# A change to a kernel

A Trainium2 kernel in Tile for eight cores. Each change is traced through the code before it is run; then its result is given, and at the end why.

## The inputs

From the reference program:

~~~python
kernel_name = 'mk_prb_d1_jaxref_r4_faa65b'
~~~

The reference program's inputs, by name, type and shape, before any split over the cores:

~~~text
L0_attn_x: bfloat16 [16, 512, 256]
L0_attn_Wq: bfloat16 [512, 256]
L0_attn_Wkv_down: bfloat16 [64, 256]
L0_attn_Wk_up: bfloat16 [512, 64]
L0_attn_Wv_up: bfloat16 [512, 64]
L0_attn_Wo: bfloat16 [256, 512]
L0_ffn_w_gate: bfloat16 [704, 256]
L0_ffn_w_up: bfloat16 [704, 256]
L0_ffn_w_down: bfloat16 [256, 704]
~~~

## The kernel

This version passes the check below.

~~~python
import concourse.bass as bass
from concourse import mybir
from concourse.kernels.custom_comms.mesh import tile_mesh_allgather_device
from concourse.libnrt import PhysicalAddress, get_dma_mask_from_physical, logical_to_physical_core_id
F32 = mybir.dt.float32
F16 = mybir.dt.float16
BF = mybir.dt.bfloat16
I32 = mybir.dt.int32
U16 = mybir.dt.uint16
A = mybir.AluOpType
AF = mybir.ActivationFunctionType
X = mybir.AxisListType.X
ALL = ("core_a", "core_b", "hbm")
GROUPS = [list(range(8))]
NT = 8
NH = 16
P1 = 3
ET = mybir.EngineType
MANUAL = {ET.SP}
STARTUP = {ET.PE, ET.DVE, ET.Activation}
MIDDLE = {ET.SP}
POST = {ET.SP}
NORM_ON_ACT = range(8)
def input_shard_spec():
    return {
        "L0_attn_x": (ALL, None, None),
        "L0_ffn_w_gate": (("core_a", "core_b"), "hbm"),
        "L0_ffn_w_up": (("core_a", "core_b"), "hbm"),
        "L0_ffn_w_down": (ALL, None),
    }
def gather_on_rank0(tc, cc, recv, out, mine):
    for arm in tc.SwitchCoreId([mybir.EngineType.Pool]):
        me = arm.logical % 8
        phys = [logical_to_physical_core_id(arm.logical - me + r, arm.node_id_4, trn_type="TRN2") for r in range(8)]
        masks = [get_dma_mask_from_physical(p, phys[0]) for p in phys]
        to = PhysicalAddress.from_phys(phys[0])
        cc.remote_dma(out[:, me], mine, remote_sem=recv, pid=to.pnc, routing_id=to.rid, dma_engine_mask=masks[me])
        if me == 0:
            cc.wait_inc(recv, sum(m.bit_count() for m in masks), acquire=[out])
def v16(ap):
    return ap.rearrange("p (b j) -> p b j", j=16)
def ajb(ap):
    return ap.rearrange("p (a j b) -> p a j b", a=4, j=16)
def bc(ap):
    return ap.rearrange("p (a b) -> p a b", a=4)[:, :, None, :].to_broadcast([128, 4, 16, 11])
MAGIC = 1.5 * 2.0**22
S14 = 2.0**14
def fp4_round(nc, y):
    yu = y.bitcast(U16)
    nc.vector.tensor_scalar(yu, yu, 255, None, A.add)
    nc.vector.tensor_scalar(yu, yu, 0xFE00, None, A.bitwise_and)
def fp4_exponent(nc, y, e):
    nc.vector.tensor_scalar(e.bitcast(I32), y.bitcast(I32), 0x7F800000, None, A.bitwise_and)
    nc.vector.tensor_scalar(e, e, 1.0, MAGIC, A.max, A.mult)
def fp4_grid(nc, y, e, y3, out, scale_bc):
    nc.gpsimd.tensor_tensor(y, y, e, A.add)
    nc.gpsimd.tensor_tensor(y, y, e, A.subtract)
    return nc.gpsimd.tensor_tensor(out, y3, scale_bc, A.mult)
def kernel(tc, ins, outs):
    nc = tc.nc
    out = outs[0]
    x = ins["L0_attn_x"]
    with (
        tc.sbuf_pool(name="const", bufs=1) as cp,
        tc.sbuf_pool(name="work", bufs=2) as wp,
        tc.sbuf_pool(name="pexp", bufs=3) as ep,
        tc.psum_pool(name="psA", bufs=2) as pA,
        tc.psum_pool(name="psB", bufs=3) as pB,
        tc.psum_pool(name="psC", bufs=3) as pC,
        tc.manual_schedule(engines=MANUAL),
    ):
        due, clock = [], [0]
        def later(n, f, *a):
            due.append((clock[0] + n, f, a))
        def tick():
            now = [d for d in due if d[0] <= clock[0]]
            due[:] = [d for d in due if d[0] > clock[0]]
            for _, f, a in now:
                f(*a)
            clock[0] += 1
        warm = cp.tile([128, 512], BF, name="warm")
        nc.vector.memset(warm[:], 0.0)
        neg = cp.tile([1, 512], F16, name="neg")
        nc.vector.memset(neg[:], -1.0)
        LT = [cp.tile([128, 1024], F16, name=f"LT{i}") for i in range(2)]
        QA = [cp.tile([128, 8, 512], F16, name=f"QA{i}") for i in range(2)]
        LR = [slice(0, 64), slice(64, 128)]
        ZR = [slice(64, 128), slice(0, 64)]
        OR = [slice(64, 65), slice(0, 1)]
        wz = warm[:].bitcast(F16)
        for i, eng in enumerate((nc.vector, nc.gpsimd)):
            eng.memset(LT[i][ZR[i], :], 0.0)
            eng.memset(QA[i][ZR[i], 0:1, :], 0.0)
        def neg_rows():
            for i in range(2):
                nc.sync.dma_start(
                    out=LT[i][OR[i], :].rearrange("p (a n) -> p a n", a=2),
                    in_=neg[:, None, :].to_broadcast([1, 2, 512]),
                )
        def zero_qa(g, n):
            for i in range(2):
                nc.sync.dma_start(out=QA[i][ZR[i], g : g + n, :], in_=wz[ZR[i], None, :].to_broadcast([64, n, 512]))
        xb = cp.tile([128, NT, 256], BF, name="xb")
        xf = x[:, :, :].rearrange("b (t p) d -> p (b t) d", p=128)
        nc.sync.dma_start(out=xb[:, 0:2, :], in_=xf[:, 0:2, :])
        nc.scalar.dma_start(out=xb[:, 2:4, :], in_=xf[:, 2:4, :])
        wkv = cp.tile([64, 256], BF, name="wkv")
        nc.scalar.dma_start(out=wkv[:], in_=ins["L0_attn_Wkv_down"][:, :])
        wk = cp.tile([128, 4, 64], BF, name="wk")
        nc.scalar.dma_start(out=wk[:], in_=ins["L0_attn_Wk_up"][:, :].rearrange("(k p) m -> p k m", p=128))
        wq = cp.tile([128, 4, 256], BF, name="wq")
        nc.scalar.dma_start(out=wq[:], in_=ins["L0_attn_Wq"][:, :].rearrange("(k p) m -> p k m", p=128))
        for i in range(2, 4):
            nc.sync.dma_start(out=xb[:, 2 * i : 2 * i + 2, :], in_=xf[:, 2 * i : 2 * i + 2, :])
        wgu = cp.tile([88, 4, 128], BF, name="wgu")
        nc.sync.dma_start(out=wgu[:, 0:2, :], in_=ins["L0_ffn_w_gate"][:, :].rearrange("(h p) c -> p h c", p=88))
        nc.sync.dma_start(out=wgu[:, 2:4, :], in_=ins["L0_ffn_w_up"][:, :].rearrange("(h p) c -> p h c", p=88))
        wd = cp.tile([32, 704], BF, name="wd")
        nc.sync.dma_start(out=wd[:], in_=ins["L0_ffn_w_down"][:, :])
        neg_rows()
        zero_qa(1, 3)
        wv = cp.tile([128, 4, 64], BF, name="wv")
        nc.sync.dma_start(out=wv[:], in_=ins["L0_attn_Wv_up"][:, :].rearrange("(k p) m -> p k m", p=128))
        wo = cp.tile([128, 2, 512], BF, name="wo")
        nc.sync.dma_start(out=wo[:], in_=ins["L0_attn_Wo"][:, :].rearrange("(k p) m -> p k m", p=128))
        zero_qa(4, 4)
        mhalf = cp.tile([128, 4], F32, name="mhalf")
        nc.vector.memset(mhalf[:], -0.5)
        idf = cp.tile([128, 128], F32, name="idf")
        nc.gpsimd.memset(idf[:], 0.0)
        nc.gpsimd.affine_select(
            out=idf[:], in_=idf[:], compare_op=A.not_equal, fill=1.0, base=0,
            pattern=[[-1, 128]], channel_multiplier=1,
        )
        idh = cp.tile([128, 128], F16, name="idh")
        idb = cp.tile([128, 128], BF, name="idb")
        dummy = cp.tile([128, 4], F32, name="dummy")
        nc.scalar.activation(dummy[:], mhalf[:], AF.Exp)
        Ln = cp.tile([128, NT, 65], F16, name="Ln")
        nc.gpsimd.memset(Ln[:, :, 64:65], 1.0)
        def warm_up(n):
            for _ in range(n):
                pwm = pB.tile([128, 512], F32, name="pwm", tag="B")
                nc.tensor.matmul(pwm[:], warm[:, 0:128], warm[:], start=True, stop=True)
        st = cp.tile([128, NT, 6], F32, name="st")
        mv = cp.tile([128, NT, 2], F32, name="mv")
        rstd = cp.tile([128, NT], F32, name="rstd")
        nmean = cp.tile([128, NT], F32, name="nmean")
        xn = cp.tile([128, NT, 256], F16, name="xn")
        xn32 = cp.tile([128, NT, 256], F32, name="xn32")
        xnT = cp.tile([128, 2, 1024], F16, name="xnT")
        def ln_stats(t0):
            for t in range(t0, t0 + 4):
                nc.vector.bn_stats(st[:, t, :], xb[:, t, :])
                if t > t0:
                    nc.vector.bn_aggr(mv[:, t - 1, :], st[:, t - 1, :])
            nc.vector.bn_aggr(mv[:, t0 + 3, :], st[:, t0 + 3, :])
        def ln_rstd(hb):
            sl = slice(4 * hb, 4 * hb + 4)
            nc.vector.tensor_scalar(rstd[:, sl], mv[:, sl, 1], 1e-5, None, A.add)
            nc.gpsimd.tensor_tensor(rstd[:, sl], rstd[:, sl], mhalf[:], A.pow)
        def ln_xn(t):
            if t >= 4:
                nc.scalar.activation(
                    xn[:, t, :], xb[:, t, :], AF.Identity, bias=nmean[:, t : t + 1], scale=rstd[:, t : t + 1]
                )
                return
            nc.vector.tensor_scalar(xn[:, t, :], xb[:, t, :], mv[:, t, 0:1], rstd[:, t : t + 1], A.subtract, A.mult)
        def ln_nmean(hb):
            sl = slice(4 * hb, 4 * hb + 4)
            nc.vector.scalar_tensor_tensor(nmean[:, sl], mv[:, sl, 0], -1.0, rstd[:, sl], A.mult, A.mult)
        def xn_transpose(hb):
            ts = range(4 * hb, 4 * hb + 4)
            for k in range(2):
                pt = pC.tile([128, 4, 128], F16, name="pt", tag="C")
                for t in ts:
                    nc.tensor.transpose(pt[:, t - 4 * hb, :], xn[:, t, k * 128 : k * 128 + 128], idh[:])
                nc.scalar.copy(xnT[:, k, hb * 512 : hb * 512 + 512], pt[:].rearrange("p a b -> p (a b)"))
        wkvT = cp.tile([128, 2, 128], F16, name="wkvT")
        Mw = cp.tile([128, 2, 4, 128], F16, name="Mw")
        def weights_qk():
            pw = pC.tile([128, 2, 64], BF, name="pw", tag="C")
            for k in range(2):
                nc.tensor.transpose(pw[:, k, :], wkv[:, k * 128 : k * 128 + 128], idb[0:64, 0:64])
            nc.scalar.copy(wkvT[:, :, 0:64], pw[:])
            nc.scalar.copy(wkvT[:, :, 64:128], pw[:])
            for par in range(2):
                pm = pA.tile([128, 2, 4, 64], F32, name="pm", tag="A")
                for mt in range(2):
                    for pr in range(4):
                        nc.tensor.matmul(
                            pm[:, mt, pr, :],
                            wq[64 * par : 64 * par + 64, pr, mt * 128 : mt * 128 + 128],
                            wk[64 * par : 64 * par + 64, pr, :],
                            start=True, stop=True,
                        )
                nc.scalar.mul(Mw[:, :, :, 64 * par : 64 * par + 64], pm[:], 0.125)
        def latents(b):
            tk = slice(b * 512, b * 512 + 512)
            pl = pC.tile([128, 512], F32, name="pl", tag="C")
            for k in range(2):
                nc.tensor.matmul(pl[:], wkvT[:, k, :], xnT[:, k, tk], start=(k == 0), stop=(k == 1))
            nc.vector.tensor_copy(LT[0][0:64, tk], pl[0:64, :])
            return lambda: nc.scalar.copy(LT[1][64:128, tk], pl[64:128, :])
        def latents_n(b):
            pn = pC.tile([128, 4, 64], F32, name="pn", tag="C")
            for t in range(4):
                for k in range(2):
                    nc.tensor.matmul(
                        pn[:, t, :], xnT[:, k, (4 * b + t) * 128 : (4 * b + t + 1) * 128], wkvT[:, k, 0:64],
                        start=(k == 0), stop=(k == 1),
                    )
            nc.scalar.copy(Ln[:, 4 * b : 4 * b + 4, 0:64], pn[:])
        def queries(g, between=None):
            b, pr = divmod(g, 4)
            pq = pC.tile([128, 512], F32, name="pq", tag="C")
            for k in range(2):
                nc.tensor.matmul(
                    pq[:], Mw[:, k, pr, :], xnT[:, k, b * 512 : b * 512 + 512], start=(k == 0), stop=(k == 1)
                )
            nc.scalar.copy(QA[0][0:64, g, :], pq[0:64, :])
            if between:
                between()
            nc.scalar.copy(QA[1][64:128, g, :], pq[64:128, :])
        wguq = cp.tile([88, 4, 128], F16, name="wguq")
        wdq = cp.tile([32, 704], F16, name="wdq")
        wsend = cp.tile([128, 544], F16, name="wsend")
        wall = cp.tile([128, 8, 544], F16, name="wall")
        nc.gpsimd.memset(wsend[64:128, 512:544], 0.0)
        wspec = {
            "gu": (88, 32, wgu[:].rearrange("p a b -> p (a b)")),
            "d": (32, 44, wd[:]),
        }
        wst = {}
        for tag, (P, NB, _) in wspec.items():
            F = NB * 16
            wst[tag] = [
                cp.tile([P, n], d, name=f"w{i}_{tag}") for i, (n, d) in enumerate(((NB, F32), (NB, F32), (F, F16)))
            ]
        def wq_scale(tag):
            P, NB, w = wspec[tag]
            nc.vector.tensor_reduce(wst[tag][0][:], v16(w), X, A.max, apply_absolute_value=True)
        def wq_inv(tag):
            P, NB, w = wspec[tag]
            am, iv, y = wst[tag]
            nc.vector.tensor_scalar(am[:], am[:], S14 / 6.0, 1e-12 * S14, A.mult, A.max)
            nc.vector.reciprocal(iv[:], am[:])
            nc.gpsimd.tensor_tensor(v16(y[:]), v16(w), iv[:, :, None].to_broadcast([P, NB, 16]), A.mult)
        def wq_round(tag):
            am, _, y = wst[tag]
            fp4_round(nc, y[:])
            if tag == "gu":
                nc.gpsimd.tensor_tensor(
                    v16(wguq[:].rearrange("p a b -> p (a b)")), v16(y[:]),
                    am[:, :, None].to_broadcast([88, 32, 16]), A.mult,
                )
            else:
                nc.vector.tensor_tensor(
                    wdq[:].rearrange("p (a j b) -> p a b j", a=4, j=16),
                    y[:].rearrange("p (a b j) -> p a b j", a=4, j=16),
                    am[:].rearrange("p (a b) -> p a b", a=4)[:, :, :, None].to_broadcast([32, 4, 11, 16]), A.mult,
                )
        def send_gu():
            pg = pC.tile([128, 4, 88], F16, name="pg", tag="C")
            for i in range(4):
                nc.tensor.transpose(pg[:, i, :], wguq[:, i, :], idh[0:88, 0:88])
            nc.vector.tensor_copy(
                wsend[:, 0:352].rearrange("p (m j b) -> p m j b", m=2, j=16),
                pg[:].rearrange("p a b -> p (a b)").rearrange("p (m b j) -> p m j b", m=2, j=16),
            )
        def send_d():
            pd = pC.tile([128, 6, 32], F16, name="pd", tag="C")
            for c in range(6):
                n = 128 if c < 5 else 64
                nc.tensor.transpose(pd[0:n, c, :], wdq[:, c * 128 : c * 128 + n], idh[0:32, 0:32])
            ds = wsend[:, 352:544].rearrange("p (c o) -> p c o", c=6)
            nc.vector.tensor_copy(ds[:, 0:5, :], pd[:, 0:5, :])
            nc.vector.tensor_copy(ds[0:64, 5, :], pd[0:64, 5, :])
            later(1, send_all)
        def send_all():
            tile_mesh_allgather_device(tc, wall[:], wsend[:], "R p f -> S p R f", replica_groups=GROUPS)
        wak = wall[:].rearrange("p (a k) n -> p a k n", k=2)
        def w_up(m, k, hf):
            return wak[:, 2 * hf : 2 * hf + 2, k, 176 * m : 176 * m + 176]
        def w_down(c):
            return wall[:, :, 352 + 32 * c : 384 + 32 * c]
        woT = cp.tile([128, 4, 256], BF, name="woT")
        BT = cp.tile([128, 4, 256], F16, name="BT")
        def weights_vo(step):
            if step == 0:
                pwo = pC.tile([128, 4, 256], BF, name="pwo", tag="C")
                for dt_ in range(4):
                    for ot in range(2):
                        nc.tensor.transpose(
                            pwo[:, dt_, ot * 128 : ot * 128 + 128], wo[:, ot, dt_ * 128 : dt_ * 128 + 128], idb[:]
                        )
                nc.scalar.copy(woT[:], pwo[:])
                return
            half = step - 1
            pb = pC.tile([128, 2, 256], F32, name="pb", tag="C")
            for par in range(2):
                ps = slice(64 * par, 64 * par + 64)
                for i in range(2):
                    pr = 2 * half + i
                    nc.tensor.matmul(pb[ps, i, :], wv[ps, pr, :], woT[ps, pr, :], start=True, stop=True)
            nc.scalar.copy(BT[:, 2 * half : 2 * half + 2, :], pb[:])
        xq = cp.tile([128, NT, 256], F16, name="xq")
        xqT = cp.tile([128, 2, 1024], F16, name="xqT")
        def normal_x(t2):
            for t in (t2, t2 + 1):
                nc.scalar.activation(
                    xn32[:, t, :], xb[:, t, :], AF.Identity, bias=nmean[:, t : t + 1], scale=rstd[:, t : t + 1]
                )
        quant_ops = {}
        fl = "p t (b j) -> p (t b) j"
        def quant_x(t2):
            d3 = xn32[:, t2 : t2 + 2, :].rearrange(fl, j=16)
            am = wp.tile([128, 32], F32, name="am_x", bufs=4)
            nc.vector.tensor_reduce(am[:], d3, X, A.max, apply_absolute_value=True)
            later(1, quant_x1, t2, d3, am)
        def quant_x1(t2, d3, am):
            nc.vector.tensor_scalar(am[:], am[:], 1.0 / 6.0, 1e-12, A.mult, A.max)
            later(1, quant_x2, t2, d3, am)
        def quant_x2(t2, d3, am):
            iv = wp.tile([128, 32], F32, name="iv_x", bufs=4)
            nc.vector.reciprocal(iv[:], am[:])
            y = wp.tile([128, 512], F32, name="y_x", bufs=3)
            nc.gpsimd.tensor_tensor(v16(y[:]), d3, iv[:, :, None].to_broadcast([128, 32, 16]), A.mult)
            later(3, quant_x3, t2, am, y)
        def quant_x3(t2, am, y):
            e = wp.tile([128, 512], F32, name="e_x")
            fp4_exponent(nc, y[:], e[:])
            quant_ops[t2] = fp4_grid(
                nc, y[:], e[:], v16(y[:]), xq[:, t2 : t2 + 2, :].rearrange(fl, j=16),
                am[:, :, None].to_broadcast([128, 32, 16]),
            )
            later(5, xq_transpose, t2)
        def xq_transpose(t2):
            px = pC.tile([128, 2, 2, 128], F16, name="px", tag="C")
            for i in range(2):
                for k in range(2):
                    nc.tensor.transpose(px[:, k, i, :], xq[:, t2 + i, k * 128 : k * 128 + 128], idh[:])
            nc.scalar.copy(xqT[:, :, t2 * 128 : t2 * 128 + 256], px[:].rearrange("p k t c -> p k (t c)"))
        On = cp.tile([128, NT, 512], F16, name="On")
        OT = cp.tile([128, 4, 1024], F16, name="OT")
        mcs, PTs, pos_ = {}, {}, {}
        def head(h):
            g, par = divmod(h, 2)
            return g, par, g // 4, g % 4
        def s_max(h, qt):
            g, par, b, pr = head(h)
            if par == 0 and qt == 0:
                mcs[g] = wp.tile([128, 2, 4], F16, name="mc", bufs=3)
            ps = pB.tile([128, 512], F32, name="ps", tag="B")
            nc.tensor.matmul(
                ps[:], QA[par][:, g, qt:512:4], LT[par][:, b * 512 : b * 512 + 512], start=True, stop=True
            )
            return g, par, qt, ps
        def s_max_reduce(g, par, qt, ps):
            nc.vector.tensor_reduce(mcs[g][:, par, qt : qt + 1], ps[:], X, A.max)
            if qt == 3:
                nc.sync.dma_start(out=QA[par][OR[par], g, :], in_=mcs[g][:, par, :])
        def scores(h, kt):
            g, par, b, pr = head(h)
            if kt == 0:
                PTs[h] = ep.tile([128, 4, 512], F16, name="PT")
            sT = pA.tile([128, 512], F32, name="sT", tag="A")
            ks = slice((4 * b + kt) * 128, (4 * b + kt) * 128 + 128)
            nc.tensor.matmul(sT[:], LT[par][:, ks], QA[par][:, g, :], start=True, stop=True)
            nc.scalar.activation(PTs[h][:, kt, :], sT[:], AF.Exp)
        def av(h, qt):
            g, par, b, pr = head(h)
            if qt == 0:
                pos_[h] = pC.tile([128, 4, 65], F32, name="po", tag="C")
            for kt in range(4):
                nc.tensor.matmul(
                    pos_[h][:, qt, :], PTs[h][:, kt, qt * 128 : qt * 128 + 128], Ln[:, 4 * b + kt, :],
                    start=(kt == 0), stop=(kt == 3),
                )
            if qt == 3:
                rl = wp.tile([128, 4], F32, name="rl", bufs=4)
                nc.vector.reciprocal(rl[:], pos_[h][:, :, 64])
                later(1, norm, h, rl)
        def norm(h, rl):
            g, par, b, pr = head(h)
            po = pos_[h]
            hh = 2 * pr + par
            if h in NORM_ON_ACT:
                for q in range(4):
                    nc.scalar.mul(On[:, 4 * b + q, hh * 64 : hh * 64 + 64], po[:, q, 0:64], rl[:, q : q + 1])
            else:
                nc.vector.tensor_tensor(
                    On[:, 4 * b : 4 * b + 4, hh * 64 : hh * 64 + 64], po[:, :, 0:64],
                    rl[:, :, None].to_broadcast([128, 4, 64]), A.mult,
                )
            if h % 2 == 1:
                later(2, o_transpose, h // 2)
        def o_transpose(g):
            b, pr = divmod(g, 4)
            pot = pC.tile([128, 4, 128], F16, name="pot", tag="C")
            for qt in range(4):
                nc.tensor.transpose(pot[:, qt, :], On[:, 4 * b + qt, pr * 128 : pr * 128 + 128], idh[:])
            nc.scalar.copy(OT[:, pr, b * 512 : b * 512 + 512], pot[:].rearrange("p a b -> p (a b)"))
        def scores2(s, i):
            qh, h = s // 4, 12 + s % 4
            g, par, b, pr = head(h)
            if i == 0:
                PTs[NH + s] = ep.tile([128, 4, 256], F16, name="PT2")
            pool, tag = (pA, "A") if s < 2 or i == 0 else (pB, "B")
            sT = pool.tile([128, 2, 256], F32, name="sT2", tag=tag)
            for k in range(2):
                ks = slice((4 + 2 * i + k) * 128, (4 + 2 * i + k) * 128 + 128)
                nc.tensor.matmul(
                    sT[:, k, :], LT[par][:, ks], QA[par][:, g, 256 * qh : 256 * qh + 256], start=True, stop=True
                )
            nc.scalar.activation(PTs[NH + s][:, 2 * i : 2 * i + 2, :], sT[:], AF.Exp)
        def av2(s, i):
            if i == 0:
                pos_[NH + s] = pC.tile([128, 2, 65], F32, name="po2", tag="C")
            po = pos_[NH + s]
            for kt in range(4):
                nc.tensor.matmul(
                    po[:, i, :], PTs[NH + s][:, kt, i * 128 : i * 128 + 128], Ln[:, 4 + kt, :],
                    start=(kt == 0), stop=(kt == 3),
                )
            if i == 1:
                rl = wp.tile([128, 2], F32, name="rl2", bufs=4)
                nc.vector.reciprocal(rl[:], po[:, :, 64])
                norm2(s, rl)
        def norm2(s, rl):
            qh, hh_ = s // 4, 4 + s % 4
            po = pos_[NH + s]
            t0 = 4 + 2 * qh
            if s < 0:
                for q in range(2):
                    nc.scalar.mul(On[:, t0 + q, hh_ * 64 : hh_ * 64 + 64], po[:, q, 0:64], rl[:, q : q + 1])
            else:
                nc.vector.tensor_tensor(
                    On[:, t0 : t0 + 2, hh_ * 64 : hh_ * 64 + 64], po[:, :, 0:64],
                    rl[:, :, None].to_broadcast([128, 2, 64]), A.mult,
                )
            if s % 2 == 1:
                later(1, o_transpose2, 2 + s % 4 // 2, qh)
        def o_transpose2(pr, qh):
            t0 = 4 + 2 * qh
            pot = pC.tile([128, 2, 128], F16, name="pot2", tag="C")
            for q in range(2):
                nc.tensor.transpose(pot[:, q, :], On[:, t0 + q, pr * 128 : pr * 128 + 128], idh[:])
            nc.scalar.copy(OT[:, pr, t0 * 128 : t0 * 128 + 256], pot[:].rearrange("p a b -> p (a b)"))
            if pr == 3:
                later(1, attn_out, 4, range(4))
                later(1, attn_out, 5, range(4))
                later(1, send_out, 2)
        def scores3(u):
            t, h = 6 + u // 4, 12 + u % 4
            g, par, b, pr = head(h)
            PTs[NH + 8 + u] = ep.tile([128, 4, 128], F16, name="PT3")
            sT = pA.tile([128, 4, 128], F32, name="sT3", tag="A")
            for kt in range(4):
                nc.tensor.matmul(
                    sT[:, kt, :], LT[par][:, (4 + kt) * 128 : (5 + kt) * 128],
                    QA[par][:, g, (t - 4) * 128 : (t - 3) * 128], start=True, stop=True,
                )
            nc.scalar.activation(PTs[NH + 8 + u][:], sT[:], AF.Exp)
            later(2, av3, u)
        def av3(u):
            po = pC.tile([128, 65], F32, name="po3", tag="C")
            for kt in range(4):
                nc.tensor.matmul(
                    po[:], PTs[NH + 8 + u][:, kt, :], Ln[:, 4 + kt, :], start=(kt == 0), stop=(kt == 3)
                )
            rl = wp.tile([128, 1], F32, name="rl3", bufs=4)
            nc.vector.reciprocal(rl[:], po[:, 64:65])
            t, hh_ = 6 + u // 4, 4 + u % 4
            nc.vector.tensor_scalar(On[:, t, hh_ * 64 : hh_ * 64 + 64], po[:, 0:64], rl[:], None, A.mult)
            if u % 2 == 1:
                later(1, o_transpose3, 2 + u % 4 // 2, t)
        def o_transpose3(pr, t):
            pot = pC.tile([128, 128], F16, name="pot3", tag="C")
            nc.tensor.transpose(pot[:], On[:, t, pr * 128 : pr * 128 + 128], idh[:])
            nc.scalar.copy(OT[:, pr, t * 128 : t * 128 + 128], pot[:])
            later(1, attn_out, t, range(pr, pr + 1))
            if pr == 3:
                later(1, send_out, t - 3)
        hh = cp.tile([128, NT, 704], F16, name="hh")
        mine = cp.tile([128, NT, 256], BF, name="mine")
        acc = cp.tile([128, 4, 256], F32, name="acc")
        hqT_s = {}
        hq_s = [cp.tile([128, 768], BF, name=f"hq{i}") for i in range(3)]
        for i in range(3):
            nc.gpsimd.memset(hq_s[i][:, 704:768], 0.0)
        def ffn_up(t, hf):
            pgu = []
            for m, pool, tag in ((0, pC, "C"), (1, pA, "A")):
                p2 = pool.tile([128, 2, 176], F32, name="p2" + tag, tag=tag)
                for k in range(2):
                    nc.tensor.matmul(
                        p2[:], xqT[:, k, t * 128 : t * 128 + 128], w_up(m, k, hf), start=(k == 0), stop=(k == 1)
                    )
                pgu.append(p2)
            sg = wp.tile([128, 2, 176], F32, name="sg", bufs=3)
            nc.scalar.activation(sg[:], pgu[0][:], AF.Silu)
            later(1, ffn_h, t, hf, sg, pgu)
        def ffn_h(t, hf, sg, pgu):
            nc.vector.scalar_tensor_tensor(
                hh[:, t, 352 * hf : 352 * hf + 352].rearrange("p (a n) -> p a n", a=2),
                sg[:], 2.0**-7, pgu[1][:], A.mult, A.mult,
            )
        def ffn_quant(t):
            hm = wp.tile([128, 44], F32, name="hm", bufs=5)
            nc.vector.tensor_reduce(
                hm[:], hh[:, t, :].rearrange("p (a j b) -> p a b j", a=4, j=16), X, A.max, apply_absolute_value=True
            )
            later(1, ffn_quant1, t, hm)
        def ffn_quant1(t, hm):
            nc.vector.tensor_scalar(hm[:], hm[:], 2.0**21 / 6.0, 1e-12 * 2.0**14, A.mult, A.max)
            hi = wp.tile([128, 44], F32, name="hi", bufs=4)
            nc.vector.reciprocal(hi[:], hm[:])
            later(1, ffn_quant2, t, hm, hi)
        def ffn_quant2(t, hm, hi):
            hi16 = wp.tile([128, 44], F16, name="hi16", bufs=4)
            nc.vector.tensor_scalar(hi16[:], hi[:], 128.0, 60000.0, A.mult, A.min)
            yh = wp.tile([128, 704], F16, name="yh", bufs=3)
            nc.gpsimd.tensor_tensor(ajb(yh[:]), ajb(hh[:, t, :]), bc(hi16[:]), A.mult)
            later(2, ffn_quant3, t, hm, yh)
        def ffn_quant3(t, hm, yh):
            fp4_round(nc, yh[:])
            nc.gpsimd.tensor_tensor(ajb(hq_s[t % 3][:, 0:704]), ajb(yh[:]), bc(hm[:]), A.mult)
        def hq_transpose(t):
            pht = pC.tile([128, 6, 128], BF, name="pht", tag="C")
            for c in range(6):
                nc.tensor.transpose(pht[:, c, :], hq_s[t % 3][:, c * 128 : c * 128 + 128], idb[:])
            hqT = wp.tile([128, 6, 128], BF, name="hqT", bufs=4)
            nc.scalar.copy(hqT[:], pht[:])
            hqT_s[t] = hqT
        def ffn_down(t, prs):
            hqT = hqT_s.pop(t)
            pf = pC.tile([128, 256], F32, name="pf", tag="C")
            nc.tensor.matmul(pf[:], idb[:], xb[:, t, :], start=True, stop=False)
            for pr in prs:
                nc.tensor.matmul(pf[:], OT[:, pr, t * 128 : t * 128 + 128], BT[:, pr, :], start=False, stop=False)
            pf3 = pf[:].rearrange("p (r o) -> p r o", r=8)
            for c in range(6):
                nc.tensor.matmul(pf3, hqT[:, c, :], w_down(c), start=False, stop=(c == 5))
            if len(prs) == 4:
                nc.scalar.copy(mine[:, t, :], pf[:])
            else:
                nc.scalar.copy(acc[:, t - 4, :], pf[:])
        pf2s = {}
        def attn_out(t, prs):
            if prs[0] == 0:
                pf2s[t] = pB.tile([128, 256], F32, name="pf2", tag="B")
            pf = pf2s[t]
            for pr in prs:
                nc.tensor.matmul(
                    pf[:], OT[:, pr, t * 128 : t * 128 + 128], BT[:, pr, :], start=(pr == 0), stop=(pr == 3)
                )
            if prs[-1] == 3:
                nc.vector.tensor_tensor(mine[:, t, :], pf[:], acc[:, t - 4, :], A.add)
        of = out[:, :, :].rearrange("(r b) (t p) d -> p r b t d", r=8, p=128)
        CH = ((0, 2), (2, 2), (4, 2), (6, 1), (7, 1))
        evs = {t0: cp.tile([128, 8, n, 256], BF, name=f"every{t0}") for t0, n in CH}
        def clear_out():
            with tc.issue_after(quant_ops[6].ins):
                for e in evs.values():
                    nc.gpsimd.memset(e[:].bitcast(F32), 0.0)
        def send_out(i):
            t0, n = CH[i]
            gather_on_rank0(tc, cc, cc.sems[i], evs[t0][:], mine[:, t0 : t0 + n, :])
            if t0 < 6:
                later(6 if t0 < 4 else 3, store_out, i)
            else:
                store_out(i)
        def store_out(i):
            t0, n = CH[i]
            for t in range(n):
                nc.sync.dma_start(out=of[:, :, t0 // 4, t0 % 4 + t, :], in_=evs[t0][:, :, t, :])
        maxes = [(h, qt) for h in range(NH) for qt in range(4)]
        pend = []
        def next_max(n=1):
            for _ in range(n):
                if maxes:
                    pend.append(s_max(*maxes.pop(0)))
        def reduce_max(n=2):
            for _ in range(n):
                if pend:
                    s_max_reduce(*pend.pop(0))
        region = tc.manual_schedule(engines=STARTUP)
        region.__enter__()
        warm_up(9)
        nc.vector.tensor_copy(idb[:], idf[:])
        nc.vector.tensor_copy(idh[:], idf[:])
        weights_qk()
        warm_up(3)
        ln_stats(0)
        ln_rstd(0)
        wq_scale("gu")
        for t in range(4):
            ln_xn(t)
        xn_transpose(0)
        ln_nmean(0)
        wq_scale("d")
        lt1 = latents(0)
        queries(0, lt1)
        wq_inv("gu")
        next_max(3)
        wq_inv("d")
        normal_x(0)
        reduce_max(1)
        wq_round("gu")
        queries(1)
        next_max(1)
        latents_n(0)
        reduce_max(1)
        next_max(1)
        quant_x(0)
        reduce_max(1)
        next_max(1)
        tick()
        reduce_max(1)
        next_max(1)
        ln_stats(4)
        ln_rstd(1)
        normal_x(2)
        tick()
        region.__exit__(None, None, None)
        region = tc.manual_schedule(engines=MIDDLE)
        region.__enter__()
        later(0, queries, 2)
        later(0, wq_round, "d")
        later(2, ln_nmean, 1)
        later(4, queries, 3)
        later(1, send_gu)
        later(2, send_d)
        for t in range(4, 8):
            later(5 + (t - 4) // 2, ln_xn, t)
        later(8, xn_transpose, 1)
        later(10, lambda: latents(1)())
        later(14, latents_n, 1)
        later(18, queries, 4)
        for n in range(1, 4):
            if n > 1:
                later((0, 0, 3, 6)[n], normal_x, 2 * n)
            later((2, 1, 4, 7)[n], quant_x, 2 * n)
        for h in range(P1):
            for i in range(4):
                scores(h, i)
                reduce_max()
                if i == 3:
                    for qt in range(4):
                        later(2 + qt, av, h, qt)
                tick()
                next_max()
        later(4, clear_out)
        for t in range(NT):
            for hf in range(2):
                ffn_up(t, hf)
                reduce_max()
                tick()
                if (2 * t + hf) % 2 == 0:
                    next_max()
        for n in range(1, 4):
            later((0, 1, 6, 11)[n], queries, 4 + n)
        for n in range(3):
            later((14, 16, 18)[n], weights_vo, n)
        region.__exit__(None, None, None)
        region = tc.manual_schedule(engines=POST)
        region.__enter__()
        with tc.collective(replica_groups=GROUPS, shared_outs=[e[:] for e in evs.values()], sems=len(CH)) as cc:
            for i in range(NT):
                t = (i + 4) % 8
                q = 4 * i + 2
                later(q, ffn_quant, t)
                later(q + 8, hq_transpose, t)
                d = q + 11
                later(d, ffn_down, t, range(4 if t < 4 else 0))
                if t in (1, 3):
                    later(d + 1, send_out, t // 2)
            n0 = 4 * (8 - P1)
            later(n0 + 26, attn_out, 6, range(2))
            later(n0 + 27, attn_out, 7, range(2))
            for h in range(P1, 12):
                for i in range(4):
                    scores(h, i)
                    reduce_max()
                    if i == 3:
                        for qt in range(4):
                            later(2 + qt, av, h, qt)
                    tick()
                    next_max()
            for s in range(4):
                for i in range(2):
                    scores2(s, i)
                    reduce_max()
                    if i == 1:
                        for q in range(2):
                            later(2 + q, av2, s, q)
                    tick()
                    next_max()
            for u in range(8):
                scores3(u)
                reduce_max()
                tick()
                next_max()
            while due:
                tick()
        region.__exit__(None, None, None)
~~~

## The check

Each version is built for the chip and then run in the instruction-level simulator with its race detector on. The run must end, and the outputs must be finite and agree with the reference within bounds. A version can fail by a data race, a semaphore race, a deadlock, NaN or inf, wrong values, a read of memory that it has not written, or a refusal by the build. The simulator fills memory that was never written with NaN and refuses most reads of bytes that still belong to an earlier tile. Tile gives a tile its slot at its first write; tiles of one tag take their slots in the order in which the code first writes them, while other ready work may be reordered; a deadlock over slots is found when the kernel is built.

## Change 1, to the kernel above

~~~diff
--- before.py
+++ after.py
@@ -14,7 +14,7 @@
 GROUPS = [list(range(8))]
 NT = 8
 NH = 16
-P1 = 3
+P1 = 2
 ET = mybir.EngineType
 MANUAL = {ET.SP}
 STARTUP = {ET.PE, ET.DVE, ET.Activation}
@@ -334,7 +334,7 @@
                 nc, y[:], e[:], v16(y[:]), xq[:, t2 : t2 + 2, :].rearrange(fl, j=16),
                 am[:, :, None].to_broadcast([128, 32, 16]),
             )
-            later(5, xq_transpose, t2)
+            later(2, xq_transpose, t2)
         def xq_transpose(t2):
             px = pC.tile([128, 2, 2, 128], F16, name="px", tag="C")
             for i in range(2):
@@ -597,15 +597,16 @@
         wq_scale("gu")
         for t in range(4):
             ln_xn(t)
+        ln_nmean(0)
         xn_transpose(0)
-        ln_nmean(0)
+        normal_x(0)
         wq_scale("d")
         lt1 = latents(0)
         queries(0, lt1)
         wq_inv("gu")
         next_max(3)
+        quant_x(0)
         wq_inv("d")
-        normal_x(0)
         reduce_max(1)
         wq_round("gu")
         queries(1)
@@ -613,7 +614,6 @@
         latents_n(0)
         reduce_max(1)
         next_max(1)
-        quant_x(0)
         reduce_max(1)
         next_max(1)
         tick()
@@ -651,7 +651,7 @@
                         later(2 + qt, av, h, qt)
                 tick()
                 next_max()
-        later(4, clear_out)
+        later(8, clear_out)
         for t in range(NT):
             for hf in range(2):
                 ffn_up(t, hf)
@@ -669,7 +669,7 @@
         with tc.collective(replica_groups=GROUPS, shared_outs=[e[:] for e in evs.values()], sems=len(CH)) as cc:
             for i in range(NT):
                 t = (i + 4) % 8
-                q = 4 * i + 2
+                q = 4 * i + (2 if i < 4 else 7)
                 later(q, ffn_quant, t)
                 later(q + 8, hq_transpose, t)
                 d = q + 11
~~~

### Trace

1. Hunks in order:
   - `P1` 3→2 touches both head loops and `n0`.
   - `xq_transpose` delay 5→2 touches `xq`, `xqT` and tag C.
   - `ln_nmean(0)`, `normal_x(0)` and `quant_x(0)` move earlier in startup (`nmean`, `xn32`, `am_x`).
   - `clear_out` delay 4→8 (`evs`, `quant_ops[6]`).
   - The `q` offset becomes 7 for i≥4 (`hm`, `yh`, `hq_s`, `hqT`, `mine`, sends).

2. Startup moves. `ln_nmean(0)` reads `mv` and `rstd`, written by `ln_stats(0)` and `ln_rstd(0)` above it. `normal_x(0)` on ACT then reads `nmean` columns 0 and 1, and `quant_x(0)` on DVE reads `xn32` tiles 0 and 1 afterwards. PE, DVE and ACT are held in written order here, yet every dependency still points backwards in that order. `next_max(3)` fills three B slots as before, and `quant_x(0)` takes no PSUM. No cycle arises.

3. Clock at the middle region. `quant_x(0)` is still called at clock 0, so `quant_x1` is due at 1. Two ticks run, so MIDDLE opens at clock 2. With P1=2 the head loop covers clocks 2..9, and `ffn_up(t,hf)` runs at 10+2t+hf, through 25.

4. Does each `xq_transpose` precede its `ffn_up`, and follow the `xq` write?
   - t2=0: x2 at 2, x3 at 5, transpose at 7; needed at 10.
   - t2=2: quant at 3, x1 at 4, x2 at 5, x3 at 8, transpose at 10; needed at 14.
   - t2=4: `normal_x` at 5, quant at 6, x3 at 11, transpose at 13; needed at 18.
   - t2=6: `normal_x` at 8, quant at 9, x3 at 14, transpose at 16; needed at 22.

   `ln_nmean(1)` runs at 4, before `normal_x(4)`. `quant_x3` writes `xq` before calling `later(2, xq_transpose, t2)`, so Tile sees the dependency.

5. Weights: `wq_round("d")` 2, `send_gu` 3, `send_d` 4, `send_all` 5. `wall` is traced before the first `ffn_up` at 10.

6. `clear_out`: issued at clock 10, due 18. `quant_ops[6]` is set at 14, so there is no missing key; 18 also precedes the collective at 26.

7. Maxima. Startup issues 7 and reduces 4, completing h=0. Middle iterations 0 and 1 reduce to 8, so h=1 is ready for `scores(1,0)` at iteration 4. The middle issues 8 more (15), the FFN 8 more (23), all reduced by its last half step. In POST at iteration j, 22+j are reduced before `scores` (23 at j=0); h needs 4h+4 at j=4(h-2), a surplus of 10 or more. `s_max` for h=8 comes at j=9, clock 35; `latents(1)` ran at 12 and `queries(4)` at 20. `queries(5..7)` run at 27, 32, 37, against first uses at 43, 51, 59. By `scores2` at clock 66 at least 62 are reduced, and h=12 needs 52. Every QA row exists in time.

8. POST clocks. Head h starts at 26+4(h-2)=18+4h, equal to the old 30+4(h-3); `scores2` stays at 66..73 and `scores3` at 74..81. `n0`=24 gives `attn_out` 6 and 7 at 76 and 77, the old values. Their OT inputs from h=11 are ready at 73. `pf2` for 6 and 7 stay open while 4 and 5 use the third B slot in turn at 78, after the last B `sT2`.

9. FFN tail. `ffn_quant` for t=4..7 at 28, 32, 36, 40; t=0..3 at 49, 53, 57, 61. `hh` tile 4 is finished by 20 and the last `ffn_h` is at 26. `hq_s` slot 0: t=6 written 40, read 44; t=0 written 53, read 57; t=3 written 65, read 69. Slot 1: 32/36, 44/48, 57/61. Slot 2: 36/40, 61/65. No overwrite before a read. `hqT` is made at q+8, popped at q+11.

10. Are OT and BT ready for `ffn_down(0)` at 60? Head 7 ends at 49, its last `av` is at 54, norm 55, `o_transpose(3)` 57. `weights_vo` runs at 40, 42, 44. The earlier `ffn_down(4)` at 39 has empty `prs`. `acc` 4..7 is written by 51, before 78.

11. Slots. C: two `po` overlap at a head boundary, leaving one for transients that open and close in one function. A: `p2A` of adjacent half steps takes two; the final one is released by `ffn_h` at 26, after `scores(2,0)` has used the other. PT peaks at 3. `y_x` and `hm` lifetimes fit 3 and 5. No slot waits on a later writer.

12. Sends: `mine` 0,1 complete at 64 and sent at 65, stored at 71; `mine` 2,3 at 72, 73, 79. `send_out(2)` follows at 78, keeping the sends in order. SP's mc transfers end before 71.

13. Riskiest is the tighter `xqT` chain; `later(2, xq_transpose, t2)` closes it three or more ticks ahead each time. The forecast is a pass, with residual risk in the scheduler's slot ordering.

Verdict before the run: it passes the check (chance of passing: 88 in 100).

### Result

The version passed the check.

## Why change 1 passed

A near version read memory that it had not written, or went out of bounds:

~~~text
concourse.bass_interp.WorkerFailure: Worker process crashed during simulation: 1 (exit code 1), 2 (exit code 1), 3 (exit code 1), 5 (exit code 1), 6 (exit code 1), 8 (exit code 1)
Worker 1 raised RuntimeError: Attempt to read data for sbuf tensor xqT_188 (id: 48) accessed memory that's uninitialized
(The other workers' errors are in this exception's `raised`, and on stderr.)
~~~

From that version to this one:

~~~diff
--- before.py
+++ after.py
@@ -335,5 +335,5 @@
                 am[:, :, None].to_broadcast([128, 32, 16]),
             )
-            later(5, xq_transpose, t2)
+            later(2, xq_transpose, t2)
         def xq_transpose(t2):
             px = pC.tile([128, 2, 2, 128], F16, name="px", tag="C")
~~~

The riskiest place is `xqT` before the first FFN tile. With `P1 = 2` the head loop covers clocks 2 to 9, so `ffn_up(0, 0)` is written at clock 10, where `P1 = 3` put it at 14.

The write chain for tiles 0 and 1 starts with `quant_x(0)`, still called at clock 0. Its steps run at 1, 2 and 5. `later(2, xq_transpose, t2)` then places the transpose and its copy into `xqT` at clock 7, before the read. The other pairs land at 10, 13 and 16, against first reads at 14, 18 and 22.

The near version keeps `later(5, xq_transpose, t2)`, which makes the first transpose due at 10. The loop body calls `ffn_up(t, hf)` and only afterwards `tick()`, so the read of `xqT[:, k, 0:128]` is written before its writer. No write exists yet for that read to depend on, which matches the message naming `xqT_188` as uninitialized. The other pairs would be at 13, 16 and 19, still in time against 14, 18 and 22, so only the pair for `t2 = 0` is late.

The rule comes from the code: an item due at clock c runs after the loop body's own call at c. With `P1 = 3` the delay of 5 was safe, because 10 precedes 14.

On a chip. No chip run of this version is shown, and a pass in the simulator leaves that open.

The trace in hindsight. Step 4 decided it: "t2=0: x2 at 2, x3 at 5, transpose at 7; needed at 10." Recounted, the margins are 3, 4, 5 and 6 ticks, which agrees with the "three or more" of step 13. 

The pass settles the slot-ordering doubt left in step 13, for the build and simulator. Step 6 also holds: `clear_out` at 18 follows `quant_ops[6]` at 14. With the old delay of 4 it would also be due at 14 and was queued earlier than that `quant_x3`, so the key would be missing (not run).

To carry over. When a change shortens the loop that precedes a consumer, recount each deferred producer's clock against the consumer's first call, and check whether the call stands before `tick()`: an item due on the same clock is then already too late.
